# A change to a kernel

A Trainium2 kernel in raw Bass. Each change is traced through the code before it is run; then its result is given, and at the end why.

## The inputs

From the reference program:

~~~python
kernel_name = 'mk_dlrm_tower_d1_rec_r8_7e53a9'
~~~

The reference program's inputs, by name, type and shape:

~~~text
dense_ctx: float32 [1024, 16]
ids: int32 [1024, 32]
tbl_0: float32 [1250, 16]
tbl_1: float32 [1000, 16]
tbl_2: float32 [1000, 16]
tbl_3: float32 [12500, 16]
tbl_4: float32 [12500, 16]
tbl_5: float32 [1250, 16]
tbl_6: float32 [1000, 16]
tbl_7: float32 [12500, 16]
tbl_8: float32 [12500, 16]
tbl_9: float32 [1250, 16]
tbl_10: float32 [125000, 16]
tbl_11: float32 [1000, 16]
tbl_12: float32 [1250, 16]
tbl_13: float32 [125000, 16]
tbl_14: float32 [1250, 16]
tbl_15: float32 [125000, 16]
tbl_16: float32 [1250, 16]
tbl_17: float32 [125000, 16]
tbl_18: float32 [125000, 16]
tbl_19: float32 [125000, 16]
tbl_20: float32 [1000, 16]
tbl_21: float32 [1000, 16]
tbl_22: float32 [12500, 16]
tbl_23: float32 [1000, 16]
tbl_24: float32 [1250, 16]
tbl_25: float32 [1250, 16]
tbl_26: float32 [1000, 16]
tbl_27: float32 [12500, 16]
tbl_28: float32 [1000, 16]
tbl_29: float32 [1000, 16]
tbl_30: float32 [125000, 16]
tbl_31: float32 [1250, 16]
W_top1: float32 [208, 512]
b_top1: float32 [512]
W_top2: float32 [512, 256]
b_top2: float32 [256]
W_top3: float32 [256, 1]
L0_rec_W0: float32 [32, 32, 64]
L0_rec_W1: float32 [32, 64, 64]
L0_rec_W2: float32 [32, 64, 64]
~~~

## The kernel

This version passes the check below.

~~~python
from contextlib import ExitStack
import numpy as np
import concourse.bass as bass
from concourse import mybir
F32 = mybir.dt.float32
I32 = mybir.dt.int32
ALU = mybir.AluOpType
ACT = mybir.ActivationFunctionType
BATCH, FIELDS, DIM, HID = 1024, 32, 16, 64
P128 = 128
QUAD = 32
TILES = BATCH // P128
DPP = 4
PPT = DIM // DPP
PAIRS = TILES * PPT
COLS = DPP * P128
CHUNK = COLS // 2
ROT = P128 // FIELDS
L1_FULL = FIELDS // 2 // ROT
L1_TILES = L1_FULL + 1
WHEEL = FIELDS + FIELDS // 2
MT = FIELDS // 4
GROUP = 4
GROUPS = 2 * MT // GROUP
TPC = FIELDS // PPT
TOP1, TOP2 = 512, 256
M1, M2 = TOP1 // P128, TOP2 // P128
HALF = BATCH // 2
def build_program(nc, dense_t, ids, tables, w0_fwd, w0_bwd, w1_cin, w2_cin,
                  w_top1_z, w_top1_dense, b_top1, w_top2, b_top2, w_top3, y_out):
    ctx = ExitStack()
    with ctx:
        def sb(name, shape, dt=F32):
            return ctx.enter_context(nc.sbuf_tensor(name, shape, dt))
        def pb(name, shape):
            return ctx.enter_context(nc.psum_tensor(name, shape, F32))
        def sem(name):
            return ctx.enter_context(nc.semaphore(name))
        ids_sb = sb("ids_sb", [P128, FIELDS], I32)
        rows = sb("rows", [P128, FIELDS, DIM])
        rows4 = sb("rows4", [P128, DIM, 4, FIELDS])
        ident = sb("ident", [P128, P128])
        x4 = sb("x4", [P128, 2, COLS])
        rot = sb("rot", [P128, 2, L1_TILES, COLS])
        z1 = sb("z1", [P128, 2, L1_TILES, COLS])
        xb = sb("xb", [P128, PPT, MT, COLS])
        z = sb("z", [P128, GROUPS, GROUP, COLS])
        r = [sb(f"r{n}", [P128, PPT, CHUNK]) for n in (1, 2, 3)]
        zacc = [sb(f"zacc{n}", [P128, CHUNK]) for n in (1, 2, 3)]
        zsum = [sb(f"zsum{n}", [P128, BATCH]) for n in (1, 2, 3)]
        w0_sb = sb("w0_sb", [P128, L1_TILES, HID])
        w0b_sb = sb("w0b_sb", [P128, L1_FULL, HID])
        w1_sb = sb("w1_sb", [P128, 2 * MT, HID])
        w2_sb = sb("w2_sb", [P128, 2 * MT, HID])
        wt1_sb = sb("wt1_sb", [P128, 3, TOP1])
        wt1d_sb = sb("wt1d_sb", [DIM, TOP1])
        wt2_sb = sb("wt2_sb", [P128, M1, TOP2])
        wt3_sb = sb("wt3_sb", [P128, M2])
        bt1_sb = sb("bt1_sb", [P128, M1])
        bt2_sb = sb("bt2_sb", [P128, M2])
        dense_sb = sb("dense_sb", [DIM, BATCH])
        h1 = xb[:, 0, :, :].rearrange("p (h m) n -> p h m n", h=2)
        h2 = xb[:, 1, 0:2 * M2, :].rearrange("p (h m) n -> p h m n", h=2)
        y_sb = xb[0:1, 2, 0:2, :].rearrange("p h n -> p (h n)")
        wheel = nc.dram_tensor("wheel", (2, WHEEL, COLS), F32, kind="Internal").ap()
        xk = [pb(f"xk{n}", [P128, 2, COLS]) for n in (2, 3)]
        acc = [pb(f"acc{n}", [P128, COLS]) for n in range(2)]
        turned = pb("turned", [P128, COLS])
        tower = pb("tower", [P128, COLS])
        h1_ps = [xk[0][:, 0, :], xk[0][:, 1, :], xk[1][:, 0, :], xk[1][:, 1, :]]
        h2_ps = [acc[0][:, :], acc[1][:, :]]
        y_ps = [turned[0:1, :], tower[0:1, :]]
        ids_loaded = [sem(f"ids_loaded{c}") for c in range(PPT)]
        gathered = [sem(f"gathered{c}") for c in range(PPT)]
        gather_let_go = sem("gather_let_go")
        ident_zero, ident_ready = sem("ident_zero"), sem("ident_ready")
        cin_w_loaded = [sem("w0_loaded"), sem("w1_loaded"), sem("w2_loaded")]
        w0_ready = sem("w0_ready")
        tower_loaded = sem("tower_loaded")
        rows_spread = sem("rows_spread")
        pair_turned = sem("pair_turned")
        x4_ready = sem("x4_ready")
        wheel_stored = [sem(f"wheel_stored{s}") for s in range(2)]
        rot_loaded = [sem(f"rot_loaded{s}") for s in range(2)]
        xb_loaded = [sem(f"xb_loaded{s}") for s in range(PPT)]
        z1_ready = sem("z1_ready")
        l1_done = sem("l1_done")
        z_ready = [sem("z2_ready"), sem("z3_ready")]
        z_used = [sem("z2_used"), sem("z3_used")]
        r_ready = [sem(f"r{n}_ready") for n in (1, 2, 3)]
        xk_ready = [sem("xk2_ready"), sem("xk3_ready")]
        summed = [sem(f"summed{n}") for n in (1, 2, 3)]
        h1_done, h1_ready = sem("h1_done"), sem("h1_ready")
        h2_done, h2_ready = sem("h2_done"), sem("h2_ready")
        y_done, y_ready, y_stored = sem("y_done"), sem("y_ready"), sem("y_stored")
        def wait(eng, s, value):
            if not isinstance(value, int) or value > 0:
                eng.wait_ge(s, value)
        def in_range(t):
            return not isinstance(t, int) or 0 <= t < PAIRS
        def steps(eng, step, last):
            for tile in range(2):
                for j in range(PPT):
                    step(tile, j)
            with eng.Fori(2, last + 1) as tile:
                for j in range(PPT):
                    step(tile, j)
            for tile in range(last + 1, TILES + 2):
                for j in range(PPT):
                    step(tile, j)
        block = ctx.enter_context(nc.Block())
        @block.sync
        def _(sp):
            def load_ids(tile, c):
                sp.dma_start(ids_sb[:, TPC * c:TPC * (c + 1)],
                             ids[bass.ts(tile, P128), TPC * c:TPC * (c + 1)]).then_inc(ids_loaded[c], 16)
            for c in range(PPT):
                load_ids(0, c)
            sp.dma_start(w0_sb[:, 0:L1_FULL, :], w0_fwd[:, 0:L1_FULL, :]).then_inc(cin_w_loaded[0], 16)
            sp.dma_start(w0_sb[0:FIELDS, L1_FULL, :], w0_fwd[0:FIELDS, L1_FULL, :]).then_inc(cin_w_loaded[0], 16)
            sp.dma_start(w0b_sb[:, :, :], w0_bwd).then_inc(cin_w_loaded[0], 16)
            sp.dma_start(w1_sb[:, :, :], w1_cin).then_inc(cin_w_loaded[1], 16)
            sp.dma_start(w2_sb[:, :, :], w2_cin).then_inc(cin_w_loaded[2], 16)
            for dst, src in ((wt1_sb[:, :, :], w_top1_z), (wt1d_sb[:, :], w_top1_dense), (wt2_sb[:, :, :], w_top2),
                             (wt3_sb[:, :], w_top3), (bt1_sb[:, :], b_top1), (bt2_sb[:, :], b_top2),
                             (dense_sb[:, :], dense_t)):
                sp.dma_start(dst, src).then_inc(tower_loaded, 16)
            def step(tile, j):
                t = PPT * tile + j
                if in_range(t):
                    sp.wait_ge(x4_ready, t + 1)
                    wait(sp, z1_ready, 2 * (t - 2) + 2)
                    sp.dma_start(wheel[j % 2], x4[0:WHEEL, j % 2, :]).then_inc(wheel_stored[j % 2], 16)
                u = t - 1
                if in_range(u):
                    s, slot = (j - 1) % PPT, (j - 1) % 2
                    wait(sp, z_ready[1], GROUPS * (u - 4) + GROUPS)
                    for v in range(MT):
                        row = FIELDS * (v % 4) + 4 * v
                        sp.dma_start(xb[:, s, v, :],
                                     x4[row:row + 4, slot, :].unsqueeze(1).broadcast_to([4, QUAD, COLS]))\
                            .then_inc(xb_loaded[s], 16)
                if in_range(t):
                    slot = j % 2
                    sp.wait_ge(wheel_stored[slot], 16 * (2 * tile + j // 2 + 1))
                    for k in range(L1_FULL):
                        src = wheel[slot, ROT * k:, :]
                        src = bass.AP(src.tensor, src.offset, [[COLS, ROT], [COLS, FIELDS], [1, COLS]])
                        sp.dma_start(rot[:, slot, k, :], src).then_inc(rot_loaded[slot], 16)
                    sp.dma_start(rot[0:FIELDS, slot, L1_FULL, :], wheel[slot, ROT * L1_FULL:, :])\
                        .then_inc(rot_loaded[slot], 16)
                c = (j + 2) % PPT
                nxt = tile + (1 if j < 2 else 2)
                if not isinstance(nxt, int) or nxt < TILES:
                    sp.wait_ge(gathered[c], 16 * TPC * nxt)
                    load_ids(nxt, c)
            for c in range(2):
                sp.wait_ge(gathered[c], 16 * TPC)
                load_ids(1, c)
            steps(sp, step, TILES - 3)
            sp.wait_ge(y_ready, 2)
            sp.dma_start(y_out, y_sb).then_inc(y_stored, 16)
            sp.wait_ge(y_stored, 16)
        @block.gpsimd
        def _(pool):
            def gather(tile, c):
                pool.wait_ge(ids_loaded[c], 16 * (tile + 1))
                wait(pool, rows_spread, tile)
                pool.sem_inc(gather_let_go, 1)
                for n in range(TPC * c, TPC * (c + 1)):
                    pool.indirect_dma_start(
                        out=rows[:, n, :], out_offset=None, in_=tables[n],
                        in_offset=bass.IndirectOffsetOnAxis(ap=ids_sb[:, n:n + 1], axis=0),
                    ).then_inc(gathered[c], 16)
            def dim_sum(n, tile, jj):
                if jj == 0:
                    return
                pool.wait_ge(r_ready[n], PPT * tile + jj + 1)
                wait(pool, summed[n], 4 * tile + jj - 1)
                first = r[n][:, 0, :] if jj == 1 else zacc[n][:, :]
                pool.tensor_tensor(zacc[n][:, :], first, r[n][:, jj, :], ALU.add).then_inc(summed[n], 1)
                if jj == PPT - 1:
                    pool.wait_ge(summed[n], 4 * tile + jj)
                    pool.tensor_tensor(zsum[n][:, bass.ts(tile, P128)], zacc[n][:, 0:P128],
                                       zacc[n][:, P128:CHUNK], ALU.add).then_inc(summed[n], 1)
            for c in range(PPT):
                gather(0, c)
            pool.memset(ident[:, :], 0.0).then_inc(ident_zero, 1)
            pool.wait_ge(ident_zero, 1)
            pool.affine_select(out=ident[:, :], in_=ident[:, :], compare_op=ALU.not_equal, fill=1.0, base=0,
                               pattern=[[-1, P128]], channel_multiplier=1).then_inc(ident_ready, 1)
            def step(tile, j):
                t = PPT * tile + j - 1
                if in_range(t):
                    slot = (j - 1) % 2
                    pool.wait_ge(rot_loaded[slot], 16 * L1_TILES * (2 * tile + (j - 1) // 2 + 1))
                    pool.wait_ge(x4_ready, t + 1)
                    wait(pool, l1_done, t - 1)
                    pool.tensor_tensor(z1[:, slot, 0:L1_FULL, :],
                                       x4[:, slot, :].unsqueeze(1).broadcast_to([P128, L1_FULL, COLS]),
                                       rot[:, slot, 0:L1_FULL, :], ALU.mult).then_inc(z1_ready, 1)
                    pool.tensor_tensor(z1[0:FIELDS, slot, L1_FULL, :], x4[0:FIELDS, slot, :],
                                       rot[0:FIELDS, slot, L1_FULL, :], ALU.mult).then_inc(z1_ready, 1)
                if not isinstance(tile, int) or tile + 1 < TILES:
                    gather(tile + 1, j)
                for n in range(3):
                    lag = 4 + n
                    i, jj = tile + (j - lag) // PPT, (j - lag) % PPT
                    if not isinstance(i, int) or 0 <= i < TILES:
                        dim_sum(n, i, jj)
            steps(pool, step, TILES - 2)
        @block.scalar
        def _(act):
            def spread_rows(tile):
                for c in range(PPT):
                    act.wait_ge(gathered[c], 16 * TPC * (tile + 1))
                wait(act, pair_turned, PPT * tile)
                src = rows[:, :, :].rearrange("p m d -> p d m").unsqueeze(2).broadcast_to([P128, DIM, 4, FIELDS])
                nc.scalar.activation(rows4[:, :, :, :], src, ACT.Copy).then_inc(rows_spread, 1)
            def relu(n, t, tile, jj, done, done_at, bank):
                act.wait_ge(done, done_at)
                wait(act, summed[n], 4 * (tile - 1) + max(jj, 1))
                nc.scalar.activation(r[n][:, jj, :], acc[bank][:, 0:CHUNK], ACT.Relu).then_inc(r_ready[n], 1)
            def spread(n, t, jj):
                act.wait_ge(r_ready[n], t + 1)
                wait(act, z_ready[n], GROUPS * t)
                for u in range(2):
                    for c in range(2):
                        cols = slice(CHUNK * c, CHUNK * (c + 1))
                        if u == 0:
                            for q in (0, 2):
                                last = nc.scalar.activation(
                                    xk[n][QUAD * q:QUAD * (q + 2), u, cols], r[n][HID * c:HID * (c + 1), jj, :], ACT.Copy)
                        else:
                            for q in range(4):
                                k0 = HID * c + QUAD * ((q + u) % 2)
                                last = nc.scalar.activation(
                                    xk[n][QUAD * q:QUAD * (q + 1), u, cols], r[n][k0:k0 + QUAD, jj, :], ACT.Copy)
                    last.then_inc(xk_ready[n], 1)
            spread_rows(0)
            def step(tile, j):
                p = PPT * tile + j
                t = p - 2
                if in_range(t):
                    relu(0, t, tile + (j - 2) // PPT, (j - 2) % PPT, l1_done, t + 1, (3 * j) % 2)
                if in_range(p):
                    slot = j % 2
                    act.wait_ge(pair_turned, p + 1)
                    wait(act, z1_ready, 2 * (p - 2) + 2)
                    wait(act, rot_loaded[slot], 16 * L1_TILES * (2 * tile + j // 2))
                    back = (j - 2) % PPT
                    wait(act, xb_loaded[back], 16 * MT * (tile + (1 if j >= 2 else 0)))
                    nc.scalar.activation(x4[:, slot, :], turned[:, :], ACT.Copy).then_inc(x4_ready, 1)
                if in_range(t):
                    spread(0, t, (j - 2) % PPT)
                t = p - 3
                if in_range(t):
                    relu(1, t, tile + (j - 3) // PPT, (j - 3) % PPT, z_used[0], GROUPS * (t + 1), (3 * j + 1) % 2)
                    spread(1, t, (j - 3) % PPT)
                if j == PPT - 1 and (not isinstance(tile, int) or tile + 1 < TILES):
                    spread_rows(tile + 1)
                t = p - 4
                if in_range(t):
                    relu(2, t, tile - 1, j, z_used[1], GROUPS * (t + 1), (3 * j + 2) % 2)
            steps(act, step, TILES - 2)
            act.wait_ge(tower_loaded, 16 * 7)
            for half in range(2):
                for m in range(M1):
                    act.wait_ge(h1_done, M1 * half + m + 1)
                    nc.scalar.activation(h1[:, half, m, :], h1_ps[m], ACT.Relu, bias=bt1_sb[:, m:m + 1])\
                        .then_inc(h1_ready, 1)
            for half in range(2):
                for m in range(M2):
                    act.wait_ge(h2_done, M2 * half + m + 1)
                    nc.scalar.activation(h2[:, half, m, :], h2_ps[m], ACT.Relu, bias=bt2_sb[:, m:m + 1])\
                        .then_inc(h2_ready, 1)
            for half in range(2):
                act.wait_ge(y_done, half + 1)
                nc.scalar.activation(y_sb[:, HALF * half:HALF * (half + 1)], y_ps[half], ACT.Copy).then_inc(y_ready, 1)
        @block.vector
        def _(dve):
            dve.wait_ge(cin_w_loaded[0], 48)
            for lo, hi, a in ((QUAD, 2 * QUAD, 0), (2 * QUAD, P128, 0), (0, P128, 1)):
                b = L1_FULL if a else 1
                nc.vector.tensor_tensor(w0_sb[lo:hi, a:b, :], w0_sb[lo:hi, a:b, :], w0b_sb[lo:hi, a:b, :],
                                        ALU.add).then_inc(w0_ready, 1)
            def products(n, t, s, tile_s):
                dve.wait_ge(xb_loaded[s], 16 * MT * (tile_s + 1))
                for g in range(GROUPS):
                    u, v0 = g // 2, GROUP * (g % 2)
                    if g % 2 == 0:
                        dve.wait_ge(xk_ready[n], 2 * t + u + 1)
                    if n == 0 and isinstance(t, int) and t == 1:
                        dve.wait_ge(z_used[0], g + 1)
                    elif n == 0:
                        wait(dve, z_used[1], GROUPS * (t - 2) + g + 1)
                    elif not (isinstance(t, int) and t == PAIRS - 1):
                        dve.wait_ge(z_used[0], GROUPS * (t + 1) + g + 1)
                    else:
                        dve.wait_ge(z_used[1], GROUPS * (t - 1) + g + 1)
                    nc.vector.tensor_tensor(z[:, g, :, :], xb[:, s, v0:v0 + GROUP, :],
                                            xk[n][:, u, :].unsqueeze(1).broadcast_to([P128, GROUP, COLS]),
                                            ALU.mult).then_inc(z_ready[n], 1)
            def step(tile, j):
                t = PPT * tile + j - 3
                if in_range(t):
                    products(0, t, (j - 3) % PPT, tile + (j - 3) // PPT)
                t = PPT * tile + j - 4
                if in_range(t):
                    products(1, t, j, tile - 1)
            steps(dve, step, TILES - 1)
        @block.tensor
        def _(pe):
            pe.wait_ge(ident_ready, 1)
            def layer1(t, slot, bank):
                pe.wait_ge(z1_ready, 2 * t + 2)
                wait(pe, r_ready[1], t - 1)
                for k in range(L1_TILES):
                    rows_k = P128 if k < L1_FULL else FIELDS
                    for c in range(2):
                        last = nc.tensor.matmul(acc[bank][HID * c:HID * (c + 1), 0:CHUNK], w0_sb[0:rows_k, k, :],
                                                z1[0:rows_k, slot, k, CHUNK * c:CHUNK * (c + 1)],
                                                start=k == 0, stop=k == L1_TILES - 1)
                last.then_inc(l1_done, 1)
            def layer(n, t, w, bank):
                for g in range(GROUPS):
                    pe.wait_ge(z_ready[n], GROUPS * t + g + 1)
                    for v in range(GROUP):
                        k = GROUP * g + v
                        for c in range(2):
                            last = nc.tensor.matmul(acc[bank][HID * c:HID * (c + 1), 0:CHUNK], w[:, k, :],
                                                    z[:, g, v, CHUNK * c:CHUNK * (c + 1)],
                                                    start=k == 0, stop=k == 2 * MT - 1)
                    last.then_inc(z_used[n], 1)
            def step(tile, j):
                p = PPT * tile + j
                t = p - 2
                if in_range(t):
                    if isinstance(t, int) and t == 0:
                        pe.wait_ge(w0_ready, 3)
                    layer1(t, j % 2, (3 * j) % 2)
                if in_range(p):
                    pe.wait_ge(rows_spread, tile + 1)
                    wait(pe, x4_ready, p)
                    for d in range(DPP):
                        last = nc.tensor.transpose(turned[:, P128 * d:P128 * (d + 1)],
                                                   rows4[:, DPP * j + d, :, :].rearrange("p g m -> p (g m)"), ident[:, :])
                    last.then_inc(pair_turned, 1)
                t = p - 3
                if in_range(t):
                    if isinstance(t, int) and t == 0:
                        pe.wait_ge(cin_w_loaded[1], 16)
                        pe.wait_ge(cin_w_loaded[2], 16)
                    wait(pe, r_ready[2], t - 1)
                    layer(0, t, w1_sb, (3 * j + 1) % 2)
                t = p - 4
                if in_range(t):
                    pe.wait_ge(r_ready[0], t + 3 if not isinstance(t, int) else min(t + 3, PAIRS))
                    if isinstance(t, int) and t == PAIRS - 1:
                        pe.wait_ge(r_ready[2], t)
                    layer(1, t, w2_sb, (3 * j + 2) % 2)
            steps(pe, step, TILES - 1)
            pe.wait_ge(tower_loaded, 16 * 7)
            for half in range(2):
                cols = slice(HALF * half, HALF * (half + 1))
                for n in range(3):
                    pe.wait_ge(summed[n], 4 * (TILES // 2) * (half + 1))
                for m in range(M1):
                    if half == 0:
                        pe.wait_ge(z_ready[m // 2], GROUPS * PAIRS)
                    else:
                        pe.wait_ge(h1_ready, m + 1)
                    ms = slice(P128 * m, P128 * (m + 1))
                    nc.tensor.matmul(h1_ps[m], wt1d_sb[:, ms], dense_sb[:, cols], start=True, stop=False)
                    for n in range(3):
                        last = nc.tensor.matmul(h1_ps[m], wt1_sb[:, n, ms], zsum[n][:, cols], start=False, stop=n == 2)
                    last.then_inc(h1_done, 1)
            for half in range(2):
                for m in range(M2):
                    if half == 0:
                        pe.wait_ge(r_ready[2], PAIRS)
                    else:
                        pe.wait_ge(h2_ready, m + 1)
                    for k in range(M1):
                        pe.wait_ge(h1_ready, M1 * half + k + 1)
                        last = nc.tensor.matmul(h2_ps[m], wt2_sb[:, k, P128 * m:P128 * (m + 1)], h1[:, half, k, :],
                                                start=k == 0, stop=k == M1 - 1)
                    last.then_inc(h2_done, 1)
            pe.wait_ge(x4_ready, PAIRS)
            for half in range(2):
                for k in range(M2):
                    pe.wait_ge(h2_ready, M2 * half + k + 1)
                    last = nc.tensor.matmul(y_ps[half], wt3_sb[:, k:k + 1], h2[:, half, k, :], start=k == 0, stop=k == M2 - 1)
                last.then_inc(y_done, 1)
def rotated(w):
    m = np.arange(FIELDS)[None, :, None]
    s = np.arange(ROT)[:, None, None] + ROT * np.arange(L1_TILES)[None, None, :]
    other = (m + s) % FIELDS
    fwd = w[m, other].reshape(P128, L1_TILES, HID)
    bwd = w[other, m].reshape(P128, L1_TILES, HID)[:, :L1_FULL]
    return np.ascontiguousarray(fwd), np.ascontiguousarray(bwd)
def interleaved(w):
    q = np.arange(4)[:, None, None, None]
    hh = np.arange(QUAD)[None, :, None, None]
    u = np.arange(2)[None, None, :, None]
    v = np.arange(MT)[None, None, None, :]
    out = w[4 * v + q, QUAD * ((q + u) % 2) + hh]
    return np.ascontiguousarray(out.reshape(P128, 2 * MT, HID))
def kernel(**inputs):
    import concourse.bacc as bacc
    from concourse.bass_utils import run_bass_kernel_spmd
    a = {k: np.asarray(v) for k, v in inputs.items()}
    w0_fwd, w0_bwd = rotated(a["L0_rec_W0"])
    z_rows = a["W_top1"][0:3 * HID].reshape(3, HID, TOP1).transpose(1, 0, 2)
    arrays = {
        "dense_t": np.ascontiguousarray(a["dense_ctx"].T),
        "ids": a["ids"],
        "w0_fwd": w0_fwd, "w0_bwd": w0_bwd,
        "w1_cin": interleaved(a["L0_rec_W1"]), "w2_cin": interleaved(a["L0_rec_W2"]),
        "w_top1_z": np.ascontiguousarray(np.concatenate([z_rows, z_rows], axis=0)),
        "w_top1_dense": np.ascontiguousarray(a["W_top1"][3 * HID:]),
        "b_top1": np.ascontiguousarray(a["b_top1"].reshape(M1, P128).T),
        "w_top2": np.ascontiguousarray(a["W_top2"].reshape(M1, P128, TOP2).transpose(1, 0, 2)),
        "b_top2": np.ascontiguousarray(a["b_top2"].reshape(M2, P128).T),
        "w_top3": np.ascontiguousarray(a["W_top3"].reshape(M2, P128).T),
    }
    for n in range(FIELDS):
        arrays[f"tbl_{n}"] = a[f"tbl_{n}"]
    nc = bacc.Bacc("TRN2", target_bir_lowering=False, num_devices=1)
    aps = {k: nc.dram_tensor(k, v.shape, mybir.dt.from_np(v.dtype), kind="ExternalInput").ap()
           for k, v in arrays.items()}
    y = nc.dram_tensor("y", (1, BATCH), F32, kind="ExternalOutput").ap()
    build_program(nc, aps["dense_t"], aps["ids"], [aps[f"tbl_{n}"] for n in range(FIELDS)],
                  aps["w0_fwd"], aps["w0_bwd"], aps["w1_cin"], aps["w2_cin"], aps["w_top1_z"],
                  aps["w_top1_dense"], aps["b_top1"], aps["w_top2"], aps["b_top2"], aps["w_top3"], y)
    result = run_bass_kernel_spmd(nc, [arrays], core_ids=[0])
    return result.results[0]["y"].reshape(BATCH, 1)
~~~

## The check

Each version is built for the chip and then run in the instruction-level simulator with its race detector on. The run must end, and the outputs must be finite and agree with the reference within bounds. A version can fail by a data race, a semaphore race, a deadlock, NaN or inf, wrong values, a read of memory that it has not written, or a refusal by the build. The simulator fills memory that was never written with NaN and refuses most reads of bytes that still belong to an earlier tile.

## Change 1, to the kernel above

~~~diff
--- before.py
+++ after.py
@@ -6,6 +6,7 @@
 I32 = mybir.dt.int32
 ALU = mybir.AluOpType
 ACT = mybir.ActivationFunctionType
+SUMS = 5
 BATCH, FIELDS, DIM, HID = 1024, 32, 16, 64
 P128 = 128
 QUAD = 32
@@ -19,6 +20,7 @@
 L1_FULL = FIELDS // 2 // ROT
 L1_TILES = L1_FULL + 1
 WHEEL = FIELDS + FIELDS // 2
+DVE_PAIRS = PPT
 MT = FIELDS // 4
 GROUP = 4
 GROUPS = 2 * MT // GROUP
@@ -27,7 +29,7 @@
 M1, M2 = TOP1 // P128, TOP2 // P128
 HALF = BATCH // 2
 def build_program(nc, dense_t, ids, tables, w0_fwd, w0_bwd, w1_cin, w2_cin,
-                  w_top1_z, w_top1_dense, b_top1, w_top2, b_top2, w_top3, y_out):
+                  w_top1, b_top1, w_top2, b_top2, w_top3, y_out):
     ctx = ExitStack()
     with ctx:
         def sb(name, shape, dt=F32):
@@ -45,20 +47,20 @@
         z1 = sb("z1", [P128, 2, L1_TILES, COLS])
         xb = sb("xb", [P128, PPT, MT, COLS])
         z = sb("z", [P128, GROUPS, GROUP, COLS])
-        r = [sb(f"r{n}", [P128, PPT, CHUNK]) for n in (1, 2, 3)]
-        zacc = [sb(f"zacc{n}", [P128, CHUNK]) for n in (1, 2, 3)]
-        zsum = [sb(f"zsum{n}", [P128, BATCH]) for n in (1, 2, 3)]
+        r12 = sb("r12", [P128, PPT, COLS])
+        r3 = sb("r3", [HID, PPT, COLS])
+        r = [r12[0:HID, :, :], r12[HID:P128, :, :], r3[:, :, :]]
+        zacc = [sb("zacc12", [P128, COLS]), sb("zacc3", [HID, COLS])]
+        zsum = [sb("zsum12", [P128, BATCH]), sb("zsum3d", [HID + DIM, BATCH])]
         w0_sb = sb("w0_sb", [P128, L1_TILES, HID])
         w0b_sb = sb("w0b_sb", [P128, L1_FULL, HID])
         w1_sb = sb("w1_sb", [P128, 2 * MT, HID])
         w2_sb = sb("w2_sb", [P128, 2 * MT, HID])
-        wt1_sb = sb("wt1_sb", [P128, 3, TOP1])
-        wt1d_sb = sb("wt1d_sb", [DIM, TOP1])
+        wt1_sb = sb("wt1_sb", [P128, 2, TOP1])
         wt2_sb = sb("wt2_sb", [P128, M1, TOP2])
         wt3_sb = sb("wt3_sb", [P128, M2])
         bt1_sb = sb("bt1_sb", [P128, M1])
         bt2_sb = sb("bt2_sb", [P128, M2])
-        dense_sb = sb("dense_sb", [DIM, BATCH])
         h1 = xb[:, 0, :, :].rearrange("p (h m) n -> p h m n", h=2)
         h2 = xb[:, 1, 0:2 * M2, :].rearrange("p (h m) n -> p h m n", h=2)
         y_sb = xb[0:1, 2, 0:2, :].rearrange("p h n -> p (h n)")
@@ -69,7 +71,7 @@
         tower = pb("tower", [P128, COLS])
         h1_ps = [xk[0][:, 0, :], xk[0][:, 1, :], xk[1][:, 0, :], xk[1][:, 1, :]]
         h2_ps = [acc[0][:, :], acc[1][:, :]]
-        y_ps = [turned[0:1, :], tower[0:1, :]]
+        y_ps = [turned[0:1, :], tower[QUAD:QUAD + 1, :]]
         ids_loaded = [sem(f"ids_loaded{c}") for c in range(PPT)]
         gathered = [sem(f"gathered{c}") for c in range(PPT)]
         gather_let_go = sem("gather_let_go")
@@ -89,7 +91,7 @@
         z_used = [sem("z2_used"), sem("z3_used")]
         r_ready = [sem(f"r{n}_ready") for n in (1, 2, 3)]
         xk_ready = [sem("xk2_ready"), sem("xk3_ready")]
-        summed = [sem(f"summed{n}") for n in (1, 2, 3)]
+        summed = [sem("summed12"), sem("summed3")]
         h1_done, h1_ready = sem("h1_done"), sem("h1_ready")
         h2_done, h2_ready = sem("h2_done"), sem("h2_ready")
         y_done, y_ready, y_stored = sem("y_done"), sem("y_ready"), sem("y_stored")
@@ -121,34 +123,33 @@
             sp.dma_start(w0b_sb[:, :, :], w0_bwd).then_inc(cin_w_loaded[0], 16)
             sp.dma_start(w1_sb[:, :, :], w1_cin).then_inc(cin_w_loaded[1], 16)
             sp.dma_start(w2_sb[:, :, :], w2_cin).then_inc(cin_w_loaded[2], 16)
-            for dst, src in ((wt1_sb[:, :, :], w_top1_z), (wt1d_sb[:, :], w_top1_dense), (wt2_sb[:, :, :], w_top2),
-                             (wt3_sb[:, :], w_top3), (bt1_sb[:, :], b_top1), (bt2_sb[:, :], b_top2),
-                             (dense_sb[:, :], dense_t)):
+            for dst, src in ((wt1_sb[:, 0, :], w_top1[0:P128, :]), (wt1_sb[0:HID + DIM, 1, :], w_top1[P128:, :]),
+                             (wt2_sb[:, :, :], w_top2), (wt3_sb[:, :], w_top3), (bt1_sb[:, :], b_top1),
+                             (bt2_sb[:, :], b_top2), (zsum[1][HID:HID + DIM, :], dense_t)):
                 sp.dma_start(dst, src).then_inc(tower_loaded, 16)
+            def spread_fields(t, tile, jj):
+                wait(sp, z_ready[1], GROUPS * (t - 4) + GROUPS)
+                for q in range(4):
+                    src = wheel[jj % 2, q:, :]
+                    src = bass.AP(src.tensor, src.offset, [[0, QUAD], [4 * COLS, MT], [1, COLS]])
+                    sp.dma_start(xb[QUAD * q:QUAD * (q + 1), jj, :, :], src).then_inc(xb_loaded[jj], 16)
             def step(tile, j):
                 t = PPT * tile + j
+                slot = j % 2
                 if in_range(t):
                     sp.wait_ge(x4_ready, t + 1)
-                    wait(sp, z1_ready, 2 * (t - 2) + 2)
-                    sp.dma_start(wheel[j % 2], x4[0:WHEEL, j % 2, :]).then_inc(wheel_stored[j % 2], 16)
-                u = t - 1
-                if in_range(u):
-                    s, slot = (j - 1) % PPT, (j - 1) % 2
-                    wait(sp, z_ready[1], GROUPS * (u - 4) + GROUPS)
-                    for v in range(MT):
-                        row = FIELDS * (v % 4) + 4 * v
-                        sp.dma_start(xb[:, s, v, :],
-                                     x4[row:row + 4, slot, :].unsqueeze(1).broadcast_to([4, QUAD, COLS]))\
-                            .then_inc(xb_loaded[s], 16)
-                if in_range(t):
-                    slot = j % 2
+                    sp.dma_start(wheel[slot], x4[0:WHEEL, slot, :]).then_inc(wheel_stored[slot], 16)
                     sp.wait_ge(wheel_stored[slot], 16 * (2 * tile + j // 2 + 1))
-                    for k in range(L1_FULL):
-                        src = wheel[slot, ROT * k:, :]
-                        src = bass.AP(src.tensor, src.offset, [[COLS, ROT], [COLS, FIELDS], [1, COLS]])
-                        sp.dma_start(rot[:, slot, k, :], src).then_inc(rot_loaded[slot], 16)
-                    sp.dma_start(rot[0:FIELDS, slot, L1_FULL, :], wheel[slot, ROT * L1_FULL:, :])\
-                        .then_inc(rot_loaded[slot], 16)
+                    for g in range(ROT):
+                        tiles = L1_TILES if g == 0 else L1_FULL
+                        src = wheel[slot, g:, :]
+                        src = bass.AP(src.tensor, src.offset, [[COLS, FIELDS], [ROT * COLS, tiles], [1, COLS]])
+                        sp.dma_start(rot[FIELDS * g:FIELDS * (g + 1), slot, 0:tiles, :], src)\
+                            .then_inc(rot_loaded[slot], 16)
+                if isinstance(t, int) and t < PPT:
+                    spread_fields(t, tile, j)
+                elif in_range(t - 1) and not (isinstance(t, int) and t == PPT):
+                    spread_fields(t - 1, tile + (j - 1) // PPT, (j - 1) % PPT)
                 c = (j + 2) % PPT
                 nxt = tile + (1 if j < 2 else 2)
                 if not isinstance(nxt, int) or nxt < TILES:
@@ -165,7 +166,7 @@
         def _(pool):
             def gather(tile, c):
                 pool.wait_ge(ids_loaded[c], 16 * (tile + 1))
-                wait(pool, rows_spread, tile)
+                wait(pool, rows_spread, PPT * tile)
                 pool.sem_inc(gather_let_go, 1)
                 for n in range(TPC * c, TPC * (c + 1)):
                     pool.indirect_dma_start(
@@ -175,25 +176,32 @@
             def dim_sum(n, tile, jj):
                 if jj == 0:
                     return
-                pool.wait_ge(r_ready[n], PPT * tile + jj + 1)
-                wait(pool, summed[n], 4 * tile + jj - 1)
-                first = r[n][:, 0, :] if jj == 1 else zacc[n][:, :]
-                pool.tensor_tensor(zacc[n][:, :], first, r[n][:, jj, :], ALU.add).then_inc(summed[n], 1)
+                t = PPT * tile + jj
+                out, zs = (r12, zsum[0]) if n == 0 else (r3, zsum[1][0:HID, :])
+                pool.wait_ge(r_ready[n + 1], t + 1)
+                wait(pool, summed[n], SUMS * tile + jj - 1)
+                first = out[:, 0, :] if jj == 1 else zacc[n][:, :]
+                pool.tensor_tensor(zacc[n][:, :], first, out[:, jj, :], ALU.add).then_inc(summed[n], 1)
                 if jj == PPT - 1:
-                    pool.wait_ge(summed[n], 4 * tile + jj)
-                    pool.tensor_tensor(zsum[n][:, bass.ts(tile, P128)], zacc[n][:, 0:P128],
-                                       zacc[n][:, P128:CHUNK], ALU.add).then_inc(summed[n], 1)
-            for c in range(PPT):
-                gather(0, c)
+                    pool.wait_ge(summed[n], SUMS * tile + 3)
+                    pool.tensor_tensor(zacc[n][:, 0:CHUNK], zacc[n][:, 0:CHUNK], zacc[n][:, CHUNK:COLS], ALU.add)\
+                        .then_inc(summed[n], 1)
+                    pool.wait_ge(summed[n], SUMS * tile + 4)
+                    pool.tensor_tensor(zs[:, bass.ts(tile, P128)], zacc[n][:, 0:P128], zacc[n][:, P128:CHUNK], ALU.add)\
+                        .then_inc(summed[n], 1)
             pool.memset(ident[:, :], 0.0).then_inc(ident_zero, 1)
             pool.wait_ge(ident_zero, 1)
             pool.affine_select(out=ident[:, :], in_=ident[:, :], compare_op=ALU.not_equal, fill=1.0, base=0,
                                pattern=[[-1, P128]], channel_multiplier=1).then_inc(ident_ready, 1)
+            for c in range(PPT):
+                gather(0, c)
             def step(tile, j):
                 t = PPT * tile + j - 1
-                if in_range(t):
+                if in_range(t) and not (isinstance(t, int) and t < DVE_PAIRS):
                     slot = (j - 1) % 2
-                    pool.wait_ge(rot_loaded[slot], 16 * L1_TILES * (2 * tile + (j - 1) // 2 + 1))
+                    if isinstance(t, int) and t == DVE_PAIRS:
+                        pool.wait_ge(z1_ready, 2 * DVE_PAIRS)
+                    pool.wait_ge(rot_loaded[slot], 16 * ROT * (2 * tile + (j - 1) // 2 + 1))
                     pool.wait_ge(x4_ready, t + 1)
                     wait(pool, l1_done, t - 1)
                     pool.tensor_tensor(z1[:, slot, 0:L1_FULL, :],
@@ -203,8 +211,8 @@
                                        rot[0:FIELDS, slot, L1_FULL, :], ALU.mult).then_inc(z1_ready, 1)
                 if not isinstance(tile, int) or tile + 1 < TILES:
                     gather(tile + 1, j)
-                for n in range(3):
-                    lag = 4 + n
+                for n in range(2):
+                    lag = 5 + n
                     i, jj = tile + (j - lag) // PPT, (j - lag) % PPT
                     if not isinstance(i, int) or 0 <= i < TILES:
                         dim_sum(n, i, jj)
@@ -215,53 +223,50 @@
                 for c in range(PPT):
                     act.wait_ge(gathered[c], 16 * TPC * (tile + 1))
                 wait(act, pair_turned, PPT * tile)
-                src = rows[:, :, :].rearrange("p m d -> p d m").unsqueeze(2).broadcast_to([P128, DIM, 4, FIELDS])
-                nc.scalar.activation(rows4[:, :, :, :], src, ACT.Copy).then_inc(rows_spread, 1)
-            def relu(n, t, tile, jj, done, done_at, bank):
+                for jj in range(PPT):
+                    dims = slice(DPP * jj, DPP * (jj + 1))
+                    src = rows[:, :, dims].rearrange("p m d -> p d m").unsqueeze(2).broadcast_to([P128, DPP, 4, FIELDS])
+                    nc.scalar.activation(rows4[:, dims, :, :], src, ACT.Copy).then_inc(rows_spread, 1)
+            def relu(n, tile, jj, done, done_at, bank):
                 act.wait_ge(done, done_at)
-                wait(act, summed[n], 4 * (tile - 1) + max(jj, 1))
-                nc.scalar.activation(r[n][:, jj, :], acc[bank][:, 0:CHUNK], ACT.Relu).then_inc(r_ready[n], 1)
+                wait(act, summed[n // 2], SUMS * (tile - 1) + max(jj, 1))
+                for c in range(2):
+                    last = nc.scalar.activation(r[n][:, jj, CHUNK * c:CHUNK * (c + 1)],
+                                                acc[bank][HID * c:HID * (c + 1), 0:CHUNK], ACT.Relu)
+                last.then_inc(r_ready[n], 1)
             def spread(n, t, jj):
                 act.wait_ge(r_ready[n], t + 1)
                 wait(act, z_ready[n], GROUPS * t)
-                for u in range(2):
-                    for c in range(2):
-                        cols = slice(CHUNK * c, CHUNK * (c + 1))
-                        if u == 0:
-                            for q in (0, 2):
-                                last = nc.scalar.activation(
-                                    xk[n][QUAD * q:QUAD * (q + 2), u, cols], r[n][HID * c:HID * (c + 1), jj, :], ACT.Copy)
-                        else:
-                            for q in range(4):
-                                k0 = HID * c + QUAD * ((q + u) % 2)
-                                last = nc.scalar.activation(
-                                    xk[n][QUAD * q:QUAD * (q + 1), u, cols], r[n][k0:k0 + QUAD, jj, :], ACT.Copy)
-                    last.then_inc(xk_ready[n], 1)
+                for q in (0, 2):
+                    last = nc.scalar.activation(xk[n][QUAD * q:QUAD * (q + 2), 0, :], r[n][:, jj, :], ACT.Copy)
+                last.then_inc(xk_ready[n], 1)
+                for q in range(4):
+                    k0 = QUAD * ((q + 1) % 2)
+                    last = nc.scalar.activation(xk[n][QUAD * q:QUAD * (q + 1), 1, :], r[n][k0:k0 + QUAD, jj, :], ACT.Copy)
+                last.then_inc(xk_ready[n], 1)
             spread_rows(0)
             def step(tile, j):
                 p = PPT * tile + j
                 t = p - 2
                 if in_range(t):
-                    relu(0, t, tile + (j - 2) // PPT, (j - 2) % PPT, l1_done, t + 1, (3 * j) % 2)
+                    relu(0, tile + (j - 2) // PPT, (j - 2) % PPT, l1_done, t + 1, (3 * j) % 2)
+                    spread(0, t, (j - 2) % PPT)
+                t = p - 3
+                if in_range(t):
+                    relu(1, tile + (j - 3) // PPT, (j - 3) % PPT, z_used[0], GROUPS * (t + 1), (3 * j + 1) % 2)
                 if in_range(p):
                     slot = j % 2
                     act.wait_ge(pair_turned, p + 1)
                     wait(act, z1_ready, 2 * (p - 2) + 2)
-                    wait(act, rot_loaded[slot], 16 * L1_TILES * (2 * tile + j // 2))
-                    back = (j - 2) % PPT
-                    wait(act, xb_loaded[back], 16 * MT * (tile + (1 if j >= 2 else 0)))
+                    wait(act, xb_loaded[(j - 2) % PPT], 16 * 4 * (tile + (1 if j >= 2 else 0)))
                     nc.scalar.activation(x4[:, slot, :], turned[:, :], ACT.Copy).then_inc(x4_ready, 1)
                 if in_range(t):
-                    spread(0, t, (j - 2) % PPT)
-                t = p - 3
-                if in_range(t):
-                    relu(1, t, tile + (j - 3) // PPT, (j - 3) % PPT, z_used[0], GROUPS * (t + 1), (3 * j + 1) % 2)
                     spread(1, t, (j - 3) % PPT)
                 if j == PPT - 1 and (not isinstance(tile, int) or tile + 1 < TILES):
                     spread_rows(tile + 1)
                 t = p - 4
                 if in_range(t):
-                    relu(2, t, tile - 1, j, z_used[1], GROUPS * (t + 1), (3 * j + 2) % 2)
+                    relu(2, tile - 1, j, z_used[1], GROUPS * (t + 1), (3 * j + 2) % 2)
             steps(act, step, TILES - 2)
             act.wait_ge(tower_loaded, 16 * 7)
             for half in range(2):
@@ -301,7 +306,19 @@
                     nc.vector.tensor_tensor(z[:, g, :, :], xb[:, s, v0:v0 + GROUP, :],
                                             xk[n][:, u, :].unsqueeze(1).broadcast_to([P128, GROUP, COLS]),
                                             ALU.mult).then_inc(z_ready[n], 1)
+            def first_products(t, slot):
+                dve.wait_ge(rot_loaded[slot], 16 * ROT * (t // 2 + 1))
+                dve.wait_ge(x4_ready, t + 1)
+                wait(dve, l1_done, t - 1)
+                nc.vector.tensor_tensor(z1[:, slot, 0:L1_FULL, :],
+                                        x4[:, slot, :].unsqueeze(1).broadcast_to([P128, L1_FULL, COLS]),
+                                        rot[:, slot, 0:L1_FULL, :], ALU.mult).then_inc(z1_ready, 1)
+                nc.vector.tensor_tensor(z1[0:FIELDS, slot, L1_FULL, :], x4[0:FIELDS, slot, :],
+                                        rot[0:FIELDS, slot, L1_FULL, :], ALU.mult).then_inc(z1_ready, 1)
             def step(tile, j):
+                t = PPT * tile + j - 1
+                if isinstance(t, int) and 0 <= t < DVE_PAIRS:
+                    first_products(t, (j - 1) % 2)
                 t = PPT * tile + j - 3
                 if in_range(t):
                     products(0, t, (j - 3) % PPT, tile + (j - 3) // PPT)
@@ -339,20 +356,20 @@
                     if isinstance(t, int) and t == 0:
                         pe.wait_ge(w0_ready, 3)
                     layer1(t, j % 2, (3 * j) % 2)
+                t = p - 3
+                if in_range(t):
+                    if isinstance(t, int) and t == 0:
+                        pe.wait_ge(cin_w_loaded[1], 16)
+                        pe.wait_ge(cin_w_loaded[2], 16)
+                    wait(pe, r_ready[2], t - 1)
+                    layer(0, t, w1_sb, (3 * j + 1) % 2)
                 if in_range(p):
-                    pe.wait_ge(rows_spread, tile + 1)
+                    pe.wait_ge(rows_spread, p + 1)
                     wait(pe, x4_ready, p)
                     for d in range(DPP):
                         last = nc.tensor.transpose(turned[:, P128 * d:P128 * (d + 1)],
                                                    rows4[:, DPP * j + d, :, :].rearrange("p g m -> p (g m)"), ident[:, :])
                     last.then_inc(pair_turned, 1)
-                t = p - 3
-                if in_range(t):
-                    if isinstance(t, int) and t == 0:
-                        pe.wait_ge(cin_w_loaded[1], 16)
-                        pe.wait_ge(cin_w_loaded[2], 16)
-                    wait(pe, r_ready[2], t - 1)
-                    layer(0, t, w1_sb, (3 * j + 1) % 2)
                 t = p - 4
                 if in_range(t):
                     pe.wait_ge(r_ready[0], t + 3 if not isinstance(t, int) else min(t + 3, PAIRS))
@@ -363,18 +380,17 @@
             pe.wait_ge(tower_loaded, 16 * 7)
             for half in range(2):
                 cols = slice(HALF * half, HALF * (half + 1))
-                for n in range(3):
-                    pe.wait_ge(summed[n], 4 * (TILES // 2) * (half + 1))
+                for n in range(2):
+                    pe.wait_ge(summed[n], SUMS * (TILES // 2) * (half + 1))
                 for m in range(M1):
                     if half == 0:
                         pe.wait_ge(z_ready[m // 2], GROUPS * PAIRS)
                     else:
                         pe.wait_ge(h1_ready, m + 1)
                     ms = slice(P128 * m, P128 * (m + 1))
-                    nc.tensor.matmul(h1_ps[m], wt1d_sb[:, ms], dense_sb[:, cols], start=True, stop=False)
-                    for n in range(3):
-                        last = nc.tensor.matmul(h1_ps[m], wt1_sb[:, n, ms], zsum[n][:, cols], start=False, stop=n == 2)
-                    last.then_inc(h1_done, 1)
+                    nc.tensor.matmul(h1_ps[m], wt1_sb[:, 0, ms], zsum[0][:, cols], start=True, stop=False)
+                    nc.tensor.matmul(h1_ps[m], wt1_sb[0:HID + DIM, 1, ms], zsum[1][:, cols], start=False, stop=True)\
+                        .then_inc(h1_done, 1)
             for half in range(2):
                 for m in range(M2):
                     if half == 0:
@@ -387,11 +403,12 @@
                                                 start=k == 0, stop=k == M1 - 1)
                     last.then_inc(h2_done, 1)
             pe.wait_ge(x4_ready, PAIRS)
-            for half in range(2):
-                for k in range(M2):
+            for k in range(M2):
+                for half in range(2):
                     pe.wait_ge(h2_ready, M2 * half + k + 1)
                     last = nc.tensor.matmul(y_ps[half], wt3_sb[:, k:k + 1], h2[:, half, k, :], start=k == 0, stop=k == M2 - 1)
-                last.then_inc(y_done, 1)
+                    if k == M2 - 1:
+                        last.then_inc(y_done, 1)
 def rotated(w):
     m = np.arange(FIELDS)[None, :, None]
     s = np.arange(ROT)[:, None, None] + ROT * np.arange(L1_TILES)[None, None, :]
@@ -411,14 +428,12 @@
     from concourse.bass_utils import run_bass_kernel_spmd
     a = {k: np.asarray(v) for k, v in inputs.items()}
     w0_fwd, w0_bwd = rotated(a["L0_rec_W0"])
-    z_rows = a["W_top1"][0:3 * HID].reshape(3, HID, TOP1).transpose(1, 0, 2)
     arrays = {
         "dense_t": np.ascontiguousarray(a["dense_ctx"].T),
         "ids": a["ids"],
         "w0_fwd": w0_fwd, "w0_bwd": w0_bwd,
         "w1_cin": interleaved(a["L0_rec_W1"]), "w2_cin": interleaved(a["L0_rec_W2"]),
-        "w_top1_z": np.ascontiguousarray(np.concatenate([z_rows, z_rows], axis=0)),
-        "w_top1_dense": np.ascontiguousarray(a["W_top1"][3 * HID:]),
+        "w_top1": a["W_top1"],
         "b_top1": np.ascontiguousarray(a["b_top1"].reshape(M1, P128).T),
         "w_top2": np.ascontiguousarray(a["W_top2"].reshape(M1, P128, TOP2).transpose(1, 0, 2)),
         "b_top2": np.ascontiguousarray(a["b_top2"].reshape(M2, P128).T),
@@ -431,7 +446,7 @@
            for k, v in arrays.items()}
     y = nc.dram_tensor("y", (1, BATCH), F32, kind="ExternalOutput").ap()
     build_program(nc, aps["dense_t"], aps["ids"], [aps[f"tbl_{n}"] for n in range(FIELDS)],
-                  aps["w0_fwd"], aps["w0_bwd"], aps["w1_cin"], aps["w2_cin"], aps["w_top1_z"],
-                  aps["w_top1_dense"], aps["b_top1"], aps["w_top2"], aps["b_top2"], aps["w_top3"], y)
+                  aps["w0_fwd"], aps["w0_bwd"], aps["w1_cin"], aps["w2_cin"], aps["w_top1"],
+                  aps["b_top1"], aps["w_top2"], aps["b_top2"], aps["w_top3"], y)
     result = run_bass_kernel_spmd(nc, [arrays], core_ids=[0])
     return result.results[0]["y"].reshape(BATCH, 1)
~~~

### Trace

1. The hunks, in order.
 - `SUMS = 5`, `DVE_PAIRS = PPT` (4): constants.
 - Inputs: `w_top1` replaces the doubled z rows and the dense rows.
 - SBUF: `r12`, `r3`, two `zacc`, two `zsum`; `dense_sb` and `wt1d_sb` go.
 - `y_ps[1]` becomes `tower[32:33]`; `summed` has two semaphores.
 - sp: tower loads, `spread_fields` from `wheel`, rot loads per `g`, no `z1_ready` wait.
 - pool: `rows_spread` counts, `dim_sum`, ident before gathers, z1 from t=4, lags 5 and 6.
 - act: `spread_rows` in four parts, relu halves, `spread`, new order, no `rot_loaded` wait.
 - dve: `first_products` for t=0..3.
 - pe: layer(0) before the transposes, `rows_spread` p+1, K=80 matmul, y loop swapped.

2. Space, bytes per partition: r 12 to 16 KiB, zacc 3 to 4, zsum 12 to 8, wt1 6 to 4, wt1d -2, dense -4. The total falls by 7 KiB.

3. Tower loads. The DMAs are wt1 part 0, wt1 part 1, wt2, wt3, bt1, bt2 and dense: 7, matching `16 * 7`. `w_top1[P128:, :]` has 208-128 = 80 rows, going to `wt1_sb[0:80, 1, :]`. Rows 0-63 weight z3 and 64-79 weight dense, matching `zsum3d`, whose rows 64-79 come by DMA and rows 0-63 from `zs`. The matmul reads only 80 rows of both, so rows 80-127 of wt1 part 1 are unwritten and unread.

4. rot contents. New: `rot[32g+m, k] = wheel[g+m+4k]`; old: partition 32s+m of tile k got row 4k+s+m. These agree. The greatest row is 31+16 = 47 for g=0 and 3+31+12 = 46 for g=3, inside the 48. Each pair gives four increments of 16. Pool waits `16 * ROT * (2*tile + (j-1)//2 + 1)`: t=4 (tile 1, j=1) gives 192, the third pair on slot 0. DVE uses t//2+1, the same count.

5. xb contents. `[[0, QUAD], [4 * COLS, MT], [1, COLS]]` from row q puts field 4v+q on partition 32q+hh; the old DMA put row 4v+q there. The largest row is 31. A source may repeat, by the Trainium skill's DMA page. Waits use `16 * 4`; are all consumers of `xb_loaded` consistent? `products` still waits `16 * MT * (tile_s + 1)`, unless MT equals 4.

6. MT is `FIELDS // 4` = 8, and no hunk changes that line or the wait at the head of `products`. So for t=0, `dve.wait_ge(xb_loaded[0], 128)`, while one pair now raises that semaphore by only 4 × 16 = 64. Where would the other 64 come from? `xb_loaded[0]` is raised next by `spread_fields(4)`. t=4 is skipped at its own step (`t == PPT`), so it is issued at sp step 5.

7. What sp step 5 needs. It first waits `x4_ready` 6. `spread_fields(4)` itself also waits `z_ready[1]` for `GROUPS * 0 + GROUPS` = 4, that is products(1, 0), which follows products(0, 0) on DVE. That alone closes a cycle: products(0, 0) waits for 128, the second 64 waits for products(1, 0), and products(1, 0) stands behind products(0, 0) on the same queue.

8. Progress up to that point.
 - Acting on p=0..2: sp stores the wheel and issues rot and `spread_fields(0..2)`. DVE does first_products(0), (1) and (2) at its steps 1-3; these need `x4_ready` 1, 2, 3 and, for t=2, `l1_done` 1.
 - PE does layer1(0) at step 2 and layer1(1) at step 3. Act does relu(0, 0), spread(0, 0) and x4(2); x4(2) needs `xb_loaded[0]` 64, which arrives.
 - DVE step 3 then enters products(0, 0) and stops at 128 with the semaphore at 64.
 - Act step 3: relu(0, 1), then `spread(0, 1)` waits `z_ready[0]` 4, given only by products(0, 0). Act stops before x4(3).
 - PE step 3: layer(0, 0) waits `z_ready[0]` 1 and stops before the transposes of pair 3.
 - sp step 3 waits `x4_ready` 4; pool waits for later x4 and gathers.
 No queue can advance, whatever the timing.

9. Could another increment raise `xb_loaded[0]`? The only `.then_inc(xb_loaded[...], 16)` is in `spread_fields`, with four per call. The old eight-DMA loop is deleted. The act wait was changed to `16 * 4`; the DVE wait was not.

10. Remaining places, briefly.
 - wheel reuse: the store of t waits `x4_ready` t+1, and x4(t) waited `z1_ready` 2(t-2)+2 and `xb_loaded` of t-2, so both readers of the slot are done.
 - z1 from two engines: pool waits `z1_ready` 8 at t=4, so increments are ordered.
 - `dim_sum` gives 3+2 = 5 per tile, and PE waits 20 and 40. relu waits `5*(tile-1) + max(jj,1)`, the add that last read the slot.
 - `dim_sum(0)` reads both halves of `r12` after `r_ready[1]`; act had already waited `r_ready[0]` t+1 in `spread(0, t)`.
 - `rows_spread`: pair p needs p+1, one part each; gather(tile) needs 4·tile. Consistent.
 - acc banks alternate in the same order, since moving the transposes touches only `turned`.
 - y: bank `tower` row 32 starts at a quadrant, and `y_done` rises for half 0, then half 1.

11. Weighing. No race or wrong index turned up in these places. The certain fault is the unchanged DVE wait of `16 * MT` = 128 against 64 per pair, met at products(0, 0) on every schedule before any output exists. The forecast is a hang: DVE, Act, PE and sp wait on each other for ever.

Verdict before the run: it deadlocks (chance of passing: 3 in 100).

### Result

The version deadlocked.

~~~text
DeadlockException: Deadlock detected!
simulate(): machine quiescent with 48 timeline(s) still parked — deadlock:
  core 0 I-1124: parked on SemWait { wait: SyncWait { sync_type: semaphore, id: 129, ant_name: Some("z2_ready"), wait_mode: sem_ge_imm, wait_value: Some(4), wait_reg: None }, receive_overhead_ns: 8 }
  core 0 I-112: parked on SemWait { wait: SyncWait { sync_type: semaphore, id: 118, ant_name: Some("x4_ready"), wait_mode: sem_ge_imm, wait_value: Some(4), wait_reg: None }, receive_overhead_ns: 0 }
  core 0 I-1748: parked on SemWait { wait: SyncWait { sync_type: semaphore, id: 123, ant_name: Some("xb_loaded0"), wait_mode: sem_ge_imm, wait_value: Some(128), wait_reg: None }, receive_overhead_ns: 11 }
[cut]
~~~

## Trying a fix

Step 6 found it: I-1748 is DVE's wait in `products` for `xb_loaded0` at 128; step 8 places `z2_ready` 4 on Act and `x4_ready` 4 on sp. The wait must count the four DMAs of `spread_fields`; `16 * MT` occurs nowhere else.

~~~diff
--- before.py
+++ after.py
@@ -291,5 +291,5 @@
                                         ALU.add).then_inc(w0_ready, 1)
             def products(n, t, s, tile_s):
-                dve.wait_ge(xb_loaded[s], 16 * MT * (tile_s + 1))
+                dve.wait_ge(xb_loaded[s], 16 * 4 * (tile_s + 1))
                 for g in range(GROUPS):
                     u, v0 = g // 2, GROUP * (g % 2)
~~~

Each `spread_fields` call raises its semaphore by 64, so pair 0 now releases `products(0, 0)`, then `z2_ready`, relu and x4(3). Refills of a slot still wait for `z_ready[1]`, so no later pair can fill the count. The risk is a hidden fault behind the hang: the two-engine z1 handover, the five sums per tile, the 80-row matmul or the output on `tower` partition 32. Counts and slot reuse recounted there agree. Chance of passing: 88 in 100.

The patched version passed the check.

The run confirms that one pair's four increments satisfy the patched wait, and no second fault showed in the simulator; the patched version was not run on a chip. The patch cures the fault: `products` still waits for all of its pair's data, with no order added and no part of the change given up. The run did not test the handover of `z1`, the 80-row matmul or the move to `tower` row 32 alone.

## Why change 1 failed

The rule, from the code: a wait may count only increments that can arrive before the wait has to pass, so a full count has to follow the number of DMAs per pair. Before change 1, the loop `for v in range(MT)` issued eight DMAs per pair, so `16 * MT` was exact on both Act and DVE. The Trainium skill's hang page lists unsatisfiable semaphore waits as a cause of hangs, so a chip would hang too (not run).

The trace in hindsight. The forecast of a hang was right; steps 6 to 8 decided it. One phrase in step 8 is false: "pool waits for later x4 and gathers". At pool step 4 the z1 work is skipped, because t = 3 is below `DVE_PAIRS`. `gather(2, 0)` has its `ids_loaded[0]` count of 48, issued at sp step 2, and stops at `rows_spread` ≥ 4 × 2 = 8, while act has given 4. The verdict does not depend on it. Step 5 names the old source loosely: the old DMA read `x4` row 32 × (v % 4) + 4v + q, a copy of field 4v + q, so the comparison holds. Apart from the `products` wait at the end of step 5, the patched version keeps the code that steps 2 to 5 and 10 examine, so its pass supports their conclusions on that code in the simulator.

To carry over. When a change alters how many DMAs raise a semaphore per item, recompute every wait on that semaphore on every engine, including waits in functions the diff does not touch.
